# A change to a kernel

A Trainium2 kernel in raw Bass. Each change is traced through the code before it is run; then its result is given, and at the end why.

## The inputs

From the reference program:

~~~python
kernel_name = 'mk_prb_d1_jaxref_r8_91d995'
~~~

The reference program's inputs, by name, type and shape:

~~~text
L0_attn_x: float32 [2, 1024, 128]
L0_attn_qkv_w: float32 [384, 128]
L0_attn_qkv_b: float32 [384]
L0_attn_out_w: float32 [128, 128]
L0_attn_out_b: float32 [128]
L0_ffn_Wqkv: float32 [6, 128, 3072]
L0_ffn_q_scale: float32 [6, 64]
L0_ffn_k_scale: float32 [6, 64]
L0_ffn_Wo: float32 [6, 1024, 128]
L0_ffn_ln_g: float32 [6, 128]
L0_ffn_ln_b: float32 [6, 128]
L0_ffn_W1: float32 [6, 128, 682]
L0_ffn_b1: float32 [6, 682]
L0_ffn_W2: float32 [6, 341, 128]
L0_ffn_b2: float32 [6, 128]
~~~

## The kernel

This version passes the check below. Parts that the changes do not touch are left out, as marked.

~~~python
from contextlib import ExitStack
import concourse.bass as bass
from concourse import mybir
F32 = mybir.dt.float32
BF16 = mybir.dt.bfloat16
I32 = mybir.dt.int32
ALU = mybir.AluOpType
ACT = mybir.ActivationFunctionType
AX = mybir.AxisListType
ds = bass.ds
P = 128
BANK = 512
EPS = 1e-5
B, T = 2, 1024
TOK = B * T
TILES = TOK // P
HEADS, HD = 16, 8
K_TOP = int(0.7 * T)
FILL = -10000.0
GROUPS = B * HEADS
QT = T // P
HALF = QT // 2
KBLK = T // P
UNITS = GROUPS * QT
SC = 2.0 ** -40
EXP_SCALE = HD ** -0.5 / SC
# ... lines 27 to 29 left out
LANE = 32
# ... lines 31 to 35 left out
class Steps:
    def __init__(self, eng, sem, base=0):
        self.eng, self.sem, self.base, self.n = eng, sem, base, 0
    def did(self, ins):
        self.n += 1
        ins.then_inc(self.sem, 1)
    def wait(self):
        self.eng.wait_ge(self.sem, self.base + self.n)
def front(nc, ctx, A, M):
    sem = lambda n: ctx.enter_context(nc.semaphore(n))
    ps = M["ps"]
    with ExitStack() as own:
# ... lines 48 to 89 left out
        s_r = sem("front_rests")
# ... lines 91 to 97 left out
        with nc.Block() as block:
# ... lines 99 to 218 left out
            def _(act):
# ... lines 220 to 226 left out
                for g in range(G):
                    act.wait_ge(s_qk, 2 * g + 2)
                    nc.scalar.activation(col(M["q_t"], g), bank(g), ACT.Identity, bias=bqs[:], scale=SC).then_inc(s_qke, 1)
                    nc.scalar.activation(col(M["k_t"], g), bank(4 + g), ACT.Identity, bias=bk[:],
                                         accum_out=k_sum[:, g // 2, g % 2:g % 2 + 1]).then_inc(s_qke, 1)
# ... lines 232 to 251 left out
def topk_attention(nc, ctx, M):
    ps = M["ps"]
# ... lines 254 to 264 left out
    s_pv = sem("products_ready")
# ... lines 266 to 272 left out
    with ExitStack() as own:
        sb = lambda n, s, d=F32: own.enter_context(nc.sbuf_tensor(n, s, d))
# ... lines 275 to 277 left out
        S = sb("scores", [P, 2, QT, T])
        drop = sb("drops", [P, QT, T], BF16)
        Y = sb("near", [P, 2, T], I32)
        ET = sb("exps_t_a", [P, 2, KBLK, P])
# ... lines 282 to 296 left out
        below = sb("below", [P, GROUPS, QT], I32)
        top8 = sb("top8", [P, GROUPS, QT, 8])
        kth = sb("kth", [P, GROUPS, QT])
# ... lines 300 to 302 left out
        bad, nxt = S[:, 0, 0, 0:UNITS], S[:, 0, 0, UNITS:2 * UNITS]
        rden = S[:, 0, 1, 0:UNITS].rearrange("p (t h) -> p t h", h=HEADS)
# ... lines 305 to 314 stand in the diff
            for j in tiles:
                i = QT * n + j
                if i >= 2:
                    pe.wait_ge(s_ev, i - 1)
                for h in range(2):
                    mm = nc.tensor.matmul(ps[:, BANK * (2 * (j % 2) + h):BANK * (2 * (j % 2) + h + 1)],
                                          qs[:, n % SLOTS, P * j:P * (j + 1)],
                                          ks[:, n % SLOTS, BANK * h:BANK * (h + 1)], start=True, stop=True)
                mm.then_inc(s_sc, 1)
        def masked_t(pe, n, j):
            i = QT * n + j
            pe.wait_ge(s_mk, i + 1)
            for h in range(2):
                if i >= 1:
                    pe.wait_ge(s_ex, 2 * i + h - 1)
                for c in range(4 * h, 4 * h + 4):
# ... lines 331 to 333 left out
                    mm = nc.tensor.matmul(out, drop[:, j, P * c:P * (c + 1)], M["minus_i"][:], start=False, stop=True)
                mm.then_inc(s_st, 1)
        def pv(pe, n, j):
# ... lines 337 to 343 left out
            for c in range(KBLK):
                lane = LANE * (c % 4)
                mm = nc.tensor.matmul(ps[lane:lane + LANE, o:o + P], M["vh"][:, n % 2, c, :], ET[:, j % 2, c, :],
                                      start=(c < 4), stop=(c >= 4))
            mm.then_inc(s_pv, 1)
        def lane_sums(pe, n, half):
            pe.wait_ge(s_po, 2 * n + half + 1)
            for q in range(4):
                o = BANK * (6 + half) + 16 * q
                mm = nc.tensor.matmul(ps[:, o:o + HD + 1], part[:, half, P * q:P * (q + 1)], M["lanes"][:],
                                      start=True, stop=True)
            mm.then_inc(s_pt, 1)
        def pe_period(pe, n):
            for what, j in PE_PLAN:
                if what == SCORES and within(n + 2):
                    scores(pe, n + 2, (j,))
                elif what == MASKED and within(n - 1):
# ... lines 361 to 368 stand in the diff
                act.wait_ge(s_th, 3 * n + k)
            for j in tiles:
# ... lines 371 to 378 left out
                nc.scalar.activation(junk_a[:, j % 2, :], S[:, g, j, :], ACT.Sign, bias=at,
                                     accum_out=cnt[:, g, k, j:j + 1]).then_inc(s_ct, 1)
# ... lines 381 to 385 left out
        def exps(act, n, j):
            i = QT * n + j
            if i >= 2:
                act.wait_ge(s_pv, i - 1)
            for h in range(2):
                act.wait_ge(s_st, 2 * i + h + 1)
                nc.scalar.activation(ET[:, j % 2, 4 * h:4 * h + 4, :], ps[:, BANK * (4 + h):BANK * (5 + h)], ACT.Exp,
                                     scale=EXP_SCALE).then_inc(s_ex, 1)
        def products_out(act, n, half):
            act.wait_ge(s_pv, QT * n + 4 * half + 4)
# ... lines 396 to 403 stand in the diff
                tiles = tuple(range(done[what], done[what] + m))
                done[what] += m
                if what in (ONE, TWO, THREE) and within(n + 1):
                    count(act, n + 1, what, tiles)
                elif what == DIST and within(n + 1):
                    distances(act, n + 1, tiles)
                elif what == EXP and within(n - 1):
# ... lines 411 to 414 left out
        def evacuate(dve, n, j):
# ... lines 416 to 418 left out
            V.tensor_scalar(S[:, n % 2, j, :], ps[:, 2 * BANK * (j % 2):2 * BANK * (j % 2 + 1)], 1.0, None,
                            ALU.mult, ALU.max, accum_out=mx[:, n, j:j + 1]).then_inc(s_ev, 1)
# ... lines 421 to 450 left out
        def exact_count(dve, n):
            g = n % 2
            for j in range(QT):
# ... lines 454 to 458 left out
                V.tensor_scalar(junk_d[:, j % 4, :], S[:, g, j, :], 0.0, None, ALU.is_ge, ALU.add,
                                accum_out=num[:, g, j:j + 1]).then_inc(s_num, 1)
# ... lines 461 to 539 left out
        def marks(dve, st):
# ... lines 541 to 567 left out
            for b in range(B):
                half = slice(UNITS // B * b, UNITS // B * (b + 1))
# ... lines 570 to 572 left out
        def normalise(dve, st):
# ... lines 574 to 579 left out
            for b in range(B):
                half = slice(QT * b, QT * (b + 1))
# ... lines 582 to 584 left out
        with nc.Block() as block:
            @block.gpsimd
            def _(pool):
                def v_head(n):
                    if n >= 2:
                        pool.wait_ge(s_pv, QT * (n - 1))
# ... lines 591 to 596 left out
            def _(sp):
# ... lines 598 to 608 left out
                            sp.dma_start(ks[row:row + HD, n % SLOTS, :], M["k_parts"][head, k, tokens]).then_inc(ready, 16)
                for n in range(GROUPS):
# ... lines 611 to 617 stand in the diff
                for n in range(-2, GROUPS + 1):
                    act_period(act, n)
            @block.vector
            def _(dve):
                st = Steps(dve, s_v)
                for n in range(-2, GROUPS + 2):
                    dve_period(dve, st, n)
                normalise(dve, st)
def repair(nc, M):
    ps = M["ps"]
    V = nc.vector
# ... lines 629 to 631 left out
    with ExitStack() as own:
        sb = lambda n, s, d=F32: own.enter_context(nc.sbuf_tensor(n, s, d))
# ... lines 634 to 636 left out
        before, before_f = sb("marks_before", [1, UNITS], I32), sb("marks_before_f", [1, UNITS])
        qr, vr = sb("q_unit", [P, P]), sb("v_unit", [P, KBLK, HD + 1])
        S, W, X, E = (sb(n, [P, T]) for n in ("r_scores", "r_left", "r_sparse", "r_exps"))
# ... lines 640 to 648 left out
        s_e = sem("r_exps_ready")
        s_t = sem("r_turned")
        s_te = sem("r_turned_out")
        s_pv = sem("r_products")
# ... lines 653 to 664 left out
                        eng.sem_inc(M["passed"], 1)
                    eng.sem_inc(M["passed"], 1)
            with eng.Else():
                eng.sem_inc(M["passed"], 1)
            eng.sem_inc(M["passed"], 1)
# ... lines 670 to 733 left out
                        dve.sem_inc(M["passed"], 1)
# ... lines 735 to 741 left out
                        dve.sem_inc(M["passed"], 1)
                        V.max(t8[:], W[:]).then_inc(s_d, 1)
                        dve.wait_ge(s_d, DVE_STEPS * k + 2 * i + 3)
                        dve.sem_inc(M["passed"], 1)
# ... lines 746 to 780 left out
BH, BD = 16, 64
INNER = BH * BD
WIN = 32
PAIRS = BH // 2
# ... lines 785 to 787 left out
MASKED = -1e30
# ... lines 789 to 791 left out
def local_transformer(nc, ctx, A, M):
    ps = M["ps"]
    sem = lambda n: ctx.enter_context(nc.semaphore(n))
    xa, xb = M["xa"], M["xb"]
    V = nc.vector
    with ExitStack() as own:
        sb = lambda n, s, d=F32: own.enter_context(nc.sbuf_tensor(n, s, d))
# ... lines 799 to 804 left out
        scales = sb("qk_scales", [P, 4, BD])
        V_SLOTS = 4
        rot = sb("rotary", [P, 4, QT, BD])
        rot_l = sb("rotary_scaled", [P, 4, QT, BD])
        mask = sb("masks", [P, QT, 2 * WIN])
        unseen = sb("masks_added", [P, QT, 2 * WIN], BF16)
# ... lines 811 to 819 stand in the diff
        vt = sb("v_tok", [P, V_SLOTS, 2, 512])
        v2 = sb("v_windows", [P, 2, 4, 512])
        inside = sb("has_window_before", [P, QT])
        rq = sb("rnorm_q_scaled", [P, 2, BH])
        less = sb("less_max", [P, BH])
        pe_ = sb("exps_b", [P, BH, 2 * WIN])
        pt = sb("exps_t", [P, PAIRS, P])
        cn = sb("ctx_b", [P, PAIRS, 2, BD])
        ct = sb("ctx_bt", [P, PAIRS, P])
        mxb, sumb, rsum = (sb(n, [P, BH]) for n in ("max_b", "sum_b", "rsum_b"))
# ... lines 830 to 842 left out
        s_q = sem("b_qk_projected")
        s_v = sem("b_v_projected")
        s_sq = sem("b_squared")
        s_qn = sem("b_qk_normed")
        s_r = sem("b_q_rotated")
        s_sin = sem("b_k_sin_ready")
        s_rk = sem("b_k_rotated")
        s_f = sem("b_ring_filled")
        s_c = sem("b_ring_emptied")
# ... lines 852 to 854 left out
        s_un = sem("b_masks_added_ready")
        s_e = sem("b_exps")
        s_v2 = (sem("b_v_windows_ready_even"), sem("b_v_windows_ready_odd"))
        s_pv = sem("b_pv")
        s_co = sem("b_ctx")
        s_y = sem("b_out_projected")
        s_yo = sem("b_attention_added")
        s_1 = sem("b_dve_norm_steps")
# ... lines 863 to 874 left out
        s_ge = sem("b_gelu")
        s_h = sem("b_hidden")
        s_o = sem("b_mlp_out")
# ... lines 878 to 880 left out
        CREDIT = 12
        V2_CREDIT = 768
# ... lines 883 to 889 stand in the diff
        def steady(table, step, what, t):
            return table[what, t] if isinstance(t, int) else table[what, 5] + step * (t - 5)
        def emptied(l, what, t, i):
            return 160 * l + steady(PLACE, 10, what, t) + i + 1 + CREDIT
# ... lines 894 to 900 stand in the diff
        def periods(eng, l, prologue, period, epilogue):
# ... lines 902 to 912 stand in the diff
        LATE = G - 1
        norm_bank = lambda g: cols(ps, g if g < LATE else 4)
        def within(t):
            return not isinstance(t, int) or 0 <= t < TILES
        with nc.Block() as block:
            @block.sync
            def _(sp):
# ... lines 920 to 926 stand in the diff
                    sp.dma_start(w_qkv[:], A["b_wqkv"][ds(l, 1)].rearrange("l p n -> (l p) n")).then_inc(s_wq, 16)
                    sp.dma_start(scales[:], A["b_scales"][ds(l, 1)].rearrange("l p a d -> (l p) a d")).then_inc(s_sc, 16)
                def weights_out(l):
                    sp.dma_start(w_o[:], A["b_wo"][ds(l, 1)].rearrange("l p c n -> (l p) c n")).then_inc(s_wo, 16)
                def weights_mlp(l):
                    for t, a in ((w1, "b_w1"), (w2, "b_w2"), (b1, "b_b1"), (vecs, "b_vecs")):
                        src = A[a][ds(l, 1)]
                        src = src.rearrange("l p c n -> (l p) c n") if a == "b_w2" else src.rearrange("l p n -> (l p) n")
                        sp.dma_start(t[:], src).then_inc(s_wf, 16)
                def v_windows(l, t1, p):
                    n = TILES * l + t1
                    sp.wait_ge(s_pv, n + 1)
                    sp.sem_inc(M["passed"], 1)
                    sp.wait_ge(s_c, emptied(l, V_, t1, 1))
                    for par in range(2):
                        for w in range(4):
# ... lines 943 to 946 left out
                            sp.dma_start(v2[lo + WIN:lo + 2 * WIN, p, w:w + 1, :], src).then_inc(s_v2[p], 16)
                            sp.dma_start(v2[lo:lo + WIN, p, w:w + 1, :], old).then_inc(s_v2[p], 16)
# ... lines 949 to 955 left out
                def period(l, t, p):
                    if within(t + 2):
                        v_windows(l, t + 2, p)
                def section(l):
                    periods(sp, l, prologue, period, lambda l: None)
                    sp.sem_inc(M["passed"], 1)
                    nxt = (l + 1) % DEPTH
                    sp.wait_ge(s_v, 4 + 2 * TILES * (l + 1))
                    sp.sem_inc(M["passed"], 1)
                    sp.wait_ge(s_rot, 4 * (l + 1))
                    sp.sem_inc(M["passed"], 1)
                    weights_attention(nxt)
                    sp.wait_ge(s_y, TILES * (l + 1))
                    sp.sem_inc(M["passed"], 1)
                    weights_out(nxt)
                    sp.wait_ge(s_fo, G + G * (l + 1))
                    sp.sem_inc(M["passed"], 1)
# ... lines 973 to 979 left out
            def _(pool):
# ... lines 981 to 985 left out
                def rotated_k(l, t1):
                    n = TILES * l + t1
                    pool.wait_ge(s_qn, 2 * n + 4)
# ... lines 989 to 1002 stand in the diff
                def period(l, t, p):
                    if within(t + 2):
                        rotated_k(l, t + 2)
                def section(l):
                    pool.wait_ge(s_sc, 16 * (l + 1))
                    pool.wait_ge(s_yo, TILES * l + 1)
                    for i in range(4):
                        nc.gpsimd.tensor_tensor(rot_l[:, i], rot[:, i], scales[:, ds(i, 1), :].to_broadcast([P, QT, BD]),
# ... lines 1011 to 1014 left out
                    for g in range(G):
# ... lines 1016 to 1018 left out
                        pool.sem_inc(M["passed"], 1)
                        nc.gpsimd.tensor_scalar(cols(xs, g), cols(xc, g), vecs[:, 0:1], vecs[:, 1:2],
                                                ALU.mult, ALU.add).then_inc(s_xn, 1)
                layers(pool, section)
            @block.tensor
# ... lines 1024 to 1040 stand in the diff
                                         start=True, stop=True).then_inc(s_v, 1)
                def turn(l, t, kind, src, halves=(0, 1)):
                    for i in halves:
                        free(l, kind, t, i)
# ... lines 1045 to 1056 stand in the diff
                        at = BANK * (6 + h % 2) + 64 * (h // 2)
                        for w in range(4):
                            mm = nc.tensor.matmul(ps[WIN * w:WIN * (w + 1), at:at + 64], left(half, h // 2, w),
                                                  right(half, h // 2, w), start=start, stop=True,
                                                  skip_group_check=not start)
                    return mm
                def scores(l, t, p):
# ... lines 1064 to 1066 left out
                    for r in range(2):
                        nc.tensor.matmul(ps[:, BANK * (6 + r):BANK * (7 + r)], ident_b[:],
                                         unseen[:, ds(t % QT, 1), :].to_broadcast([P, PAIRS, 2 * WIN]),
                                         start=True, stop=False, skip_group_check=True)
                    pe.wait_ge(s_c, emptied(l, TK_, t, 1))
# ... lines 1072 to 1095 stand in the diff
                    mm.then_inc(s_y, 1)
                def mean(l, g):
                    pe.wait_ge(s_x, 2 * G * l + 2 * g + 2)
                    nc.tensor.matmul(norm_bank(g), M["mean_w"][:], cols(xs, g), start=True, stop=True).then_inc(s_mean, 1)
                def variance(l, g):
# ... lines 1101 to 1122 stand in the diff
                            mean(l, g)
# ... lines 1124 to 1143 stand in the diff
                    periods(pe, l, prologue, period, epilogue)
                    pe.wait_ge(s_wf, 64 * (l + 1))
                    pe.wait_ge(s_sd, G * l + LATE)
# ... lines 1147 to 1155 left out
                def up(l, g):
                    pe.wait_ge(s_xn, G * l + g + 1)
                    for c, (o, m) in enumerate(CH):
                        pe.wait_ge(s_ge, 3 * (G * l + g) + c + 1)
                        nc.tensor.matmul(ps[0:m, BANK * (1 + c):BANK * (2 + c)], w1[:, DI + o:DI + o + m], cols(xs, g),
                                         start=True, stop=True).then_inc(s_g, 1)
                        pe.wait_ge(s_h, 3 * (G * l + g) + c + 1)
                        nc.tensor.matmul(ps[0:m, BANK * (5 + c):BANK * (6 + c)], w1[:, o:o + m], cols(xs, g),
                                         start=True, stop=True).then_inc(s_a, 1)
                def down(l, g):
                    pe.wait_ge(s_fo, G + G * l + g)
                    for c, (o, m) in enumerate(CH):
                        pe.wait_ge(s_h, 3 + 3 * (G * l + g) + c + 1)
                        mm = nc.tensor.matmul(ps[:, 0:BANK], w2[0:m, c, :], hid[0:m, g % 2, c, :],
                                              start=(c == 0), stop=(c == 2))
                    mm.then_inc(s_o, 1)
                layers(pe, section)
            @block.scalar
            def _(act):
                def stage(l, t1, p1):
                    n = TILES * l + t1
                    b, at = tile_at(t1)
                    act.wait_ge(s_v, 2 * n + 2)
                    for lo, sh in ((0, 1), (64, 0)):
                        src = xa[lo:lo + 64, ds(b, 1), ds(at + sh, P)].rearrange("p b t -> p (b t)")
                        nc.scalar.copy(xst[lo:lo + 64, p1, :], src).then_inc(s_xst, 1)
                def halo(l, t, p):
                    n = TILES * l + t
                    act.wait_ge(s_s, n + 1)
                    if isinstance(t, int) and t == 0:
                        act.wait_ge(s_c, 160 * l + CREDIT)
                    else:
                        act.wait_ge(s_c, emptied(l, TK_, t - 1, 1))
                    act.sem_inc(M["passed"], 1)
                    nc.scalar.activation(k_t[:, p, :, 0:WIN], k_t[:, 1 - p, :, P:P + WIN], ACT.Identity,
                                         scale=inside[:, ds(t % QT, 1)]).then_inc(s_halo, 1)
                def out_of_ring(i, dst):
                    nc.scalar.activation(dst, ring(i), ACT.Identity).then_inc(s_c, 1)
                def squares(l, t, i):
                    n = TILES * l + t
                    if i == 0 and not (isinstance(t, int) and t == 0):
                        act.wait_ge(s_1, N_STEPS * n - N_STEPS + 4)
                        act.sem_inc(M["passed"], 1)
                    act.wait_ge(s_q, 2 * n + i + 1)
                    nc.scalar.activation(sq[:, BH * i:BH * (i + 1), :], ps[:, 2 * BANK * i:2 * BANK * (i + 1)],
                                         ACT.Square).then_inc(s_sq, 1)
                def v_out(l, t, p, halves=(0, 1)):
                    n = TILES * l + t
                    act.wait_ge(s_v2[p], 128 * (n - p) - 256 + V2_CREDIT)
                    act.wait_ge(s_v2[1 - p], 128 * (n + p) - 256 + V2_CREDIT)
                    for i in halves:
                        act.wait_ge(s_v, 4 + 2 * n + i + 1)
                        out_of_ring(i, vt[:, ds(t % V_SLOTS, 1), i, :])
                def turned_out(l, t, what, dst, halves=(0, 1)):
                    for i in halves:
                        act.wait_ge(s_f, filled(l, what, t, i))
                        out_of_ring(i, dst(slice(4 * i, 4 * i + 4)))
                def exps(l, t, p):
                    act.wait_ge(s_sub, TILES * l + t + 1)
                    act.sem_inc(M["passed"], 1)
# ... lines 1216 to 1255 stand in the diff
                def epilogue(l):
                    turned_out(l, TILES - 1, CT_, lambda c: ct[:, c, :])
                def section(l):
                    act.wait_ge(s_fo, G * (l + 1))
                    periods(act, l, prologue, period, epilogue)
# ... lines 1261 to 1268 left out
                def shifted(l, g):
                    b, at = g * BANK // T, g * BANK % T
                    act.wait_ge(s_yo, TILES * l + 4 * g + 5)
# ... lines 1272 to 1280 left out
                def gelus(l, g):
                    for c, (o, m) in enumerate(CH):
                        act.wait_ge(s_g, 3 * (G * l + g) + c + 1)
                        act.wait_ge(s_h, 3 * (G * l + g) + c + 1)
                        nc.scalar.activation(gel[0:m, c, :], ps[0:m, BANK * (1 + c):BANK * (2 + c)], ACT.Gelu,
                                             bias=b1[0:m, 3 + c:4 + c]).then_inc(s_ge, 1)
                act.wait_ge(s_const, 3)
                act.wait_ge(s_un, 4)
                layers(act, section)
            @block.vector
            def _(dve):
                def norms(l, t1, p1):
# ... lines 1293 to 1297 left out
                    st.wait()
                    st.did(V.tensor_scalar(ss[:], ss[:], 1e-24, None, ALU.max))
                    st.wait()
                    st.did(V.tensor_scalar(yr[:].bitcast(I32), ss[:].bitcast(I32), -0.5, RSQRT_BITS, ALU.mult, ALU.add))
                    st.did(V.tensor_scalar(a_half[:], ss[:], -0.5, None, ALU.mult))
                    st.wait()
                    for _ in range(3):
                        st.did(V.tensor_tensor(tr[:], yr[:], yr[:], ALU.mult))
                        st.wait()
                        st.did(V.tensor_tensor(tr[:], tr[:], a_half[:], ALU.mult))
# ... lines 1308 to 1344 stand in the diff
                    st.wait()
                    V.scalar_tensor_tensor(out=less[:], in0=mxb[:], scalar=-1.0, in1=rq[:, p, :],
                                           op0=ALU.mult, op1=ALU.mult).then_inc(s_sub, 1)
                def row_sums(l, t):
# ... lines 1349 to 1355 stand in the diff
                    dve.wait_ge(s_2, S_STEPS * (n + 1))
                    dve.wait_ge(s_pv, 2 + n + 1)
                    for r in range(2):
                        ins = V.tensor_tensor(
                            cn[:, :, r, :], ps[:, BANK * (6 + r):BANK * (7 + r)].rearrange("p (c e) -> p c e", e=BD),
                            rsum[:].rearrange("p (c r) -> p r c", r=2)[:, r, :].unsqueeze(2).to_broadcast([P, PAIRS, BD]),
                            ALU.mult)
                    ins.then_inc(s_co, 1)
                def added(l, t):
                    n = TILES * l + t
                    b, at = tile_at(t)
                    dve.wait_ge(s_y, n + 1)
                    x = lambda s: s[:, ds(b, 1), ds(at + 1, P)].rearrange("p b t -> p (b t)")
# ... lines 1369 to 1394 stand in the diff
                def section(l):
                    dve.wait_ge(s_rot, 4 * (l + 1))
                    periods(dve, l, prologue, period, epilogue)
# ... lines 1398 to 1415 left out
                def hidden(l, g):
                    dve.wait_ge(s_o, G * l + g + 1)
                    for c, (o, m) in enumerate(CH):
                        dve.wait_ge(s_ge, 3 + 3 * (G * l + g) + c + 1)
                        dve.wait_ge(s_a, 3 * (G * l + g) + c + 1)
                        V.scalar_tensor_tensor(out=hid[0:m, g % 2, c, :], in0=ps[0:m, BANK * (5 + c):BANK * (6 + c)],
                                               scalar=b1[0:m, c:c + 1], in1=gel[0:m, c, :],
                                               op0=ALU.add, op1=ALU.mult).then_inc(s_h, 1)
# ... lines 1424 to 1435 left out
def join(nc, A, M, out):
    ps = M["ps"]
    V = nc.vector
    with ExitStack() as own:
        sb = lambda n, s: own.enter_context(nc.sbuf_tensor(n, s, F32))
        sem = lambda n: own.enter_context(nc.semaphore(n))
        x0, w, bias = sb("x_again", [P, TOK]), sb("w_out_a", [P, P]), sb("b_out_a", [P, 1])
        ct, y = sb("ctx_a_t", [P, TOK]), sb("y", [P, TOK])
        s_ld, s_t, s_te, s_y, s_1, s_out = (sem(n) for n in (
            "join_loads", "join_turned", "join_turned_out", "join_projected", "join_added", "join_stores"))
        col = lambda t, g: t[:, BANK * g:BANK * (g + 1)]
        with nc.Block() as block:
# ... lines 1448 to 1456 left out
            def _(pe):
                for g in range(G):
                    for t in range(4 * g, 4 * g + 4):
                        mm = nc.tensor.transpose(ps[:, P * t:P * (t + 1)], M["ctx"][:, t, :], M["ident"][:])
# ... lines 1461 to 1481 left out
def build(nc, A, out):
    with ExitStack() as ctx:
        sb = lambda n, s, d=F32: ctx.enter_context(nc.sbuf_tensor(n, s, d))
        M = {
            "ps": ctx.enter_context(nc.psum_tensor("ps", [P, 8 * BANK], F32)),
# ... lines 1487 to 1489 left out
        M["passed"] = ctx.enter_context(nc.semaphore("waits_passed"))
        with ExitStack() as own:
# ... lines 1492 to 1496 left out
            with ExitStack() as early:
                se = lambda n, s, d=F32: early.enter_context(nc.sbuf_tensor(n, s, d))
                M.update({
# ... lines 1500 to 1502 left out
                    "parts": early.enter_context(nc.semaphore("parts_ready")),
# ... lines 1504 to 1515 left out
    half = np.arange(0, BD, 2, dtype=f)
# ... lines 1517 to 1521 left out
    scale = (base[None, :] ** power[:, None]).astype(f)
# ... lines 1523 to 1572 left out
~~~

## The check

Each version is built for the chip and then run in the instruction-level simulator with its race detector on. The run must end, and the outputs must be finite and agree with the reference within bounds. A version can fail by a data race, a semaphore race, a deadlock, NaN or inf, wrong values, a read of memory that it has not written, or a refusal by the build. The simulator fills memory that was never written with NaN and refuses most reads of bytes that still belong to an earlier tile. The race detector takes semaphore waits and drains, with what follows from them, as order. Queue order serves between TensorE's matmuls and transposes, except in the row-tile case below; on another engine it does not order a compute instruction's write after an earlier compute instruction's read, whatever the distance. It also counts as data races, when nothing orders them, two engines on one PSUM bank and 32-partition quadrant, reads included; two matmuls from different row tiles of one tiling mode into one bank and quadrant; and two Pool instructions in which different Q7 cores both read or both write the same 16 partitions, the cores being counted from each operand's start partition. A wait on an engine's compute instruction covers its earlier compute instructions. Most reads of SBUF or PSUM bytes last written under another tensor's name are refused, padding included.

## Change 1, to the kernel above

~~~diff
--- before.py
+++ after.py
@@ -305,10 +305,10 @@
         V = nc.vector
         within = lambda n: 0 <= n < GROUPS
         SCORES, MASKED, WITH_V, SUMS = range(4)
-        PE_PLAN = ((MASKED, 0), (SCORES, 0), (SCORES, 1), (MASKED, 1), (WITH_V, 0), (MASKED, 2), (WITH_V, 1), (MASKED, 3),
-                   (WITH_V, 2), (MASKED, 4), (WITH_V, 3), (SUMS, 0), (SCORES, 2), (SCORES, 3), (MASKED, 5), (WITH_V, 4),
+        PE_PLAN = ((MASKED, 0), (SUMS, 1), (SCORES, 0), (SCORES, 1), (MASKED, 1), (WITH_V, 0), (MASKED, 2), (WITH_V, 1), (MASKED, 3),
+                   (WITH_V, 2), (MASKED, 4), (WITH_V, 3), (SCORES, 2), (SUMS, 0), (SCORES, 3), (MASKED, 5), (WITH_V, 4),
                    (SCORES, 4), (MASKED, 6), (WITH_V, 5), (SCORES, 5), (SCORES, 6), (MASKED, 7), (WITH_V, 6),
-                   (SCORES, 7), (WITH_V, 7), (SUMS, 1))
+                   (SCORES, 7), (WITH_V, 7))
         def scores(pe, n, tiles):
             if tiles[0] == 0:
                 pe.wait_ge(s_qk[n % SLOTS], 32 * SPLIT * SPLIT * (n // SLOTS + 1))
@@ -361,8 +361,8 @@
                     masked_t(pe, n - 1, j)
                 elif what == WITH_V and within(n - 1):
                     pv(pe, n - 1, j)
-                elif what == SUMS and within(n - 1):
-                    lane_sums(pe, n - 1, j)
+                elif what == SUMS and within(n - 1 - j):
+                    lane_sums(pe, n - 1 - j, j)
         def count(act, n, k, tiles):
             b, h, g = n // HEADS, n % HEADS, n % 2
             if k > 0 and tiles[0] == 0:
@@ -396,8 +396,8 @@
             nc.scalar.activation(part[:, half, :], ps[:, BANK * (6 + half):BANK * (7 + half)],
                                  ACT.Identity).then_inc(s_po, 1)
         ONE, TWO, THREE, DIST, EXP, OUT = range(6)
-        PLAN = ((ONE, 6), (EXP, 1), (ONE, 2), (EXP, 1), (TWO, 6), (EXP, 1), (TWO, 2), (EXP, 1), (OUT, 1), (THREE, 6),
-                (EXP, 1), (THREE, 2), (EXP, 1), (DIST, 3), (EXP, 1), (DIST, 3), (EXP, 1), (DIST, 2), (OUT, 1))
+        PLAN = ((ONE, 6), (EXP, 1), (ONE, 2), (EXP, 1), (TWO, 6), (EXP, 1), (TWO, 2), (EXP, 1), (THREE, 3), (OUT, 1),
+                (THREE, 3), (EXP, 1), (THREE, 2), (EXP, 1), (DIST, 3), (EXP, 1), (DIST, 3), (EXP, 1), (DIST, 2), (OUT, 1))
         def act_period(act, n):
             done = [0] * 6
             for what, m in PLAN:
@@ -611,7 +611,7 @@
                     stacks(n)
             @block.tensor
             def _(pe):
-                for n in range(-2, GROUPS + 1):
+                for n in range(-2, GROUPS + 2):
                     pe_period(pe, n)
             @block.scalar
             def _(act):
@@ -811,9 +811,11 @@
         ident_b = sb("ident_bf16", [P, P], BF16)
         xst = sb("x_tile", [P, 2, P])
         sq = sb("squares", [P, 2 * BH, BD])
-        qk = sb("qk_normed", [P, 2 * BH, BD])
-        rc = sb("qk_cos", [P, 2 * BH, BD])
-        rs = sb("qk_sin", [P, 2 * BH, BD])
+        kn = sb("k_normed", [P, BH, BD])
+        rc = sb("k_cos", [P, BH, BD])
+        rs = sb("k_sin", [P, BH, BD])
+        rq_cos, rq_sin = sb("q_cos", [P, BH, BD]), sb("q_sin", [P, BH, BD])
+        q_rot = sb("q_rotated", [P, 2, BH, BD])
         ss, a_half, yr, tr = (sb(n, [P, 2 * BH]) for n in ("sum_sq", "neg_half", "rnorm", "newton"))
         q_t = sb("q_tt", [P, PAIRS, P])
         k_t = sb("k_tt", [P, 2, PAIRS, WIN + P])
@@ -883,7 +885,7 @@
         V_, CT_, PT_, TQ_, TK_ = "v", "ctx turned", "probs turned", "q turned", "k turned"
         USES = [(V_, 0), (V_, 1), (TQ_, 0), (TK_, 0)]
         for n_ in range(TILES + 1):
-            in_period = ((CT_, n_ - 1), (V_, n_ + 2), (PT_, n_), (TQ_, n_ + 1), (TK_, n_ + 1))
+            in_period = ((CT_, n_ - 1), (PT_, n_), (TQ_, n_ + 1), (TK_, n_ + 1), (V_, n_ + 2))
             USES += [(what, t) for what, t in in_period if 0 <= t < TILES]
         PLACE = {use: 2 * i for i, use in enumerate(USES)}
         FILLS = {use: 2 * i for i, use in enumerate(u for u in USES if u[0] != V_)}
@@ -894,7 +896,7 @@
         def filled(l, what, t, i):
             return 8 * TILES * l + steady(FILLS, 8, what, t) + i + 1 + 2
         H2 = BD // 2
-        N_STEPS, S_STEPS = 3 + 13 + 1, 2
+        N_STEPS, S_STEPS = 3 + 13 + 1, 3
         def layers(eng, section):
             with eng.Fori(0, DEPTH) as l:
                 section(l)
@@ -902,11 +904,11 @@
             prologue(l)
             period(l, 0, 0)
             period(l, 1, 1)
-            with eng.Fori(0, TILES // 2 - 2) as i:
+            with eng.Fori(0, TILES // 2 - 3) as i:
                 period(l, 2 * i + 2, 0)
                 period(l, 2 * i + 3, 1)
-            period(l, TILES - 2, 0)
-            period(l, TILES - 1, 1)
+            for t in range(TILES - 4, TILES):
+                period(l, t, t % 2)
             epilogue(l)
         cols = lambda t, g: t[:, BANK * g:BANK * (g + 1)]
         EARLY = range(G - 1)
@@ -920,7 +922,7 @@
                 sp.dma_start(rot[:], A["b_rot"]).then_inc(s_fix, 16)
                 sp.dma_start(mask[:], A["b_mask"]).then_inc(s_fix, 16)
                 for s, k in ((s_v, 4), (s_qn, 2), (s_c, CREDIT), (s_yo, 1), (s_co, 1), (s_fo, G), (s_s, 2),
-                             (s_f, 2), (s_pv, 2), (s_h, 3), (s_ge, 3), (s_o, 2), (s_e, 1),
+                             (s_f, 2), (s_pv, 2), (s_h, 3), (s_ge, 3), (s_o, 2), (s_e, 2),
                              (s_v2[0], V2_CREDIT), (s_v2[1], V2_CREDIT)):
                     sp.sem_inc(s, k)
                 def weights_attention(l):
@@ -989,14 +991,14 @@
                     if not (isinstance(t1, int) and t1 == 0):
                         pool.wait_ge(s_rk, n)
                         pool.wait_ge(s_f, filled(l, TK_, t1 - 1, 1))
-                    nc.gpsimd.tensor_tensor(rc[:, BH:, :], qk[:, BH:, :],
+                    nc.gpsimd.tensor_tensor(rc[:], kn[:],
                                             rot_l[:, 2, ds(t1 % QT, 1), :].to_broadcast([P, BH, BD]), ALU.mult).then_inc(s_sin, 1)
                     for a in range(2):
                         nc.gpsimd.tensor_tensor(
-                            rs[:, BH:, H2 * a:H2 * (a + 1)], qk[:, BH:, H2 * (1 - a):H2 * (2 - a)],
+                            rs[:, :, H2 * a:H2 * (a + 1)], kn[:, :, H2 * (1 - a):H2 * (2 - a)],
                             rot_l[:, 3, ds(t1 % QT, 1), H2 * a:H2 * (a + 1)].to_broadcast([P, BH, H2]), ALU.mult).then_inc(s_sin, 1)
                     pool.wait_ge(s_sin, 3 * n + 3)
-                    nc.gpsimd.tensor_tensor(rs[:, BH:, :], rs[:, BH:, :], rc[:, BH:, :], ALU.add).then_inc(s_rk, 1)
+                    nc.gpsimd.tensor_tensor(rs[:], rs[:], rc[:], ALU.add).then_inc(s_rk, 1)
                 def prologue(l):
                     rotated_k(l, 0)
                     rotated_k(l, 1)
@@ -1024,17 +1026,15 @@
             def _(pe):
                 def free(l, what, t, i):
                     pe.wait_ge(s_c, emptied(l, what, t, i) - 2)
-                def project(l, t1, p1, between=lambda i: None):
+                def project(l, t1, p1, which):
                     n = TILES * l + t1
                     pe.wait_ge(s_xst, 2 * n + 2)
-                    for i in range(4):
-                        if i % 2 == 0:
-                            pe.wait_ge(s_qn, 2 * n + i // 2 + 1)
+                    pe.wait_ge(s_qn, 2 * n + which + 1)
+                    for i in (2 * which, 2 * which + 1):
                         mm = nc.tensor.matmul(ps[:, BANK * i:BANK * (i + 1)], xst[:, p1, :],
                                               w_qkv[:, BANK * i:BANK * (i + 1)], start=True, stop=True)
-                        if i % 2:
-                            mm.then_inc(s_q, 1)
-                            between(i // 2)
+                    mm.then_inc(s_q, 1)
+                def project_v(l, t1, p1):
                     for i in range(2):
                         free(l, V_, t1, i)
                         nc.tensor.matmul(ring(i), xst[:, p1, :], w_qkv[:, QK + BANK * i:QK + BANK * (i + 1)],
@@ -1045,12 +1045,19 @@
                         for c in range(4):
                             mm = nc.tensor.transpose(ring(i)[:, P * c:P * (c + 1)], src(4 * i + c), M["ident"][:])
                         mm.then_inc(s_f, 1)
-                def turn_q(l, t):
+                def turn_q(l, t, p):
                     pe.wait_ge(s_r, TILES * l + t + 1)
-                    turn(l, t, TQ_, lambda c: rs[:, 2 * c:2 * c + 2, :])
-                def turn_k(l, t, halves=(0, 1)):
+                    turn(l, t, TQ_, lambda c: q_rot[:, p, 2 * c:2 * c + 2, :])
+                def turn_k(l, t):
                     pe.wait_ge(s_rk, TILES * l + t + 1)
-                    turn(l, t, TK_, lambda c: rs[:, BH + 2 * c:BH + 2 * c + 2, :], halves)
+                    turn(l, t, TK_, lambda c: rs[:, 2 * c:2 * c + 2, :])
+                def turn_probs(l, t):
+                    if within(t - 1):
+                        pe.wait_ge(s_yo, TILES * l + t + 1)
+                    for i in range(2):
+                        pe.wait_ge(s_e, 2 + 2 * (TILES * l + t) + i + 1)
+                        pe.sem_inc(M["passed"], 1)
+                        turn(l, t, PT_, lambda c: pe_[:, 2 * c:2 * c + 2, :], (i,))
                 def windows(left, right, heads=range(BH), start=True):
                     for h in heads:
                         half = slice(64 * (h % 2), 64 * (h % 2) + 64)
@@ -1072,24 +1079,21 @@
                     pe.sem_inc(M["passed"], 1)
                     windows(lambda half, c, w: q_t[half, c, WIN * w:WIN * (w + 1)],
                             lambda half, c, w: k_t[half, p, c, WIN * w:WIN * (w + 2)], start=False).then_inc(s_s, 1)
-                def probs_v(l, t, p, *between):
+                def probs_v(l, t, p):
                     n = TILES * l + t
                     pe.wait_ge(s_v2[p], 128 * (n - p) + 256 + V2_CREDIT)
-                    pe.wait_ge(s_c, emptied(l, PT_, t, 1))
-                    pe.sem_inc(M["passed"], 1)
-                    cuts = (0, BH // 2, 3 * BH // 4, BH) if between else (0, BH)
-                    for i in range(len(cuts) - 1):
+                    for i in range(2):
+                        pe.wait_ge(s_c, emptied(l, PT_, t, i))
+                        pe.sem_inc(M["passed"], 1)
                         mm = windows(lambda half, c, w: pt[half, c, WIN * w:WIN * (w + 1)],
-                                     lambda half, c, w: v2[half, p, w, 64 * c:64 * (c + 1)], range(cuts[i], cuts[i + 1]))
-                        if i < len(between):
-                            between[i]()
+                                     lambda half, c, w: v2[half, p, w, 64 * c:64 * (c + 1)],
+                                     range(BH // 2 * i, BH // 2 * (i + 1)))
                     mm.then_inc(s_pv, 1)
                 def turn_ctx(l, t, halves=(0, 1)):
                     pe.wait_ge(s_co, TILES * l + t + 2)
                     turn(l, t, CT_, lambda c: cn[:, c, :, :], halves)
-                def project_out(l, t, last):
+                def project_out(l, t):
                     pe.wait_ge(s_c, emptied(l, CT_, t, 1))
-                    pe.wait_ge(s_c, emptied(l, *last, 0))
                     for c in range(PAIRS):
                         mm = nc.tensor.matmul(ring(0)[:, 0:P], w_o[:, c, :], ct[:, c, :],
                                               start=(c == 0), stop=(c == PAIRS - 1))
@@ -1101,22 +1105,22 @@
                     pe.wait_ge(s_xq, G * l + g + 1)
                     nc.tensor.matmul(norm_bank(g), M["mean_w"][:], cols(xq, g), start=True, stop=True).then_inc(s_var, 1)
                 def prologue(l):
-                    project(l, 0, 0)
-                    project(l, 1, 1)
-                    turn_q(l, 0)
+                    for t in range(2):
+                        project(l, t, t, 0)
+                        project(l, t, t, 1)
+                        project_v(l, t, t)
+                    turn_q(l, 0, 0)
                     turn_k(l, 0)
+                    project(l, 2, 0, 0)
+                    project(l, 2, 0, 1)
                 def period(l, t, p):
                     scores(l, t, p)
-                    def ctx_half(i):
-                        if within(t - 1):
-                            if i == 0:
-                                pe.wait_ge(s_yo, TILES * l + t)
-                            turn_ctx(l, t - 1, (i,))
-                    if within(t + 2):
-                        project(l, t + 2, p, ctx_half)
-                    else:
-                        ctx_half(0)
-                        ctx_half(1)
+                    if within(t - 1):
+                        pe.wait_ge(s_yo, TILES * l + t)
+                        turn_ctx(l, t - 1)
+                        project_out(l, t - 1)
+                    if within(t + 3):
+                        project(l, t + 3, 1 - p, 0)
                     if isinstance(t, int) and t == TILES - 2:
                         pe.wait_ge(s_qn, 2 * TILES * (l + 1) + 2)
                         for g in EARLY:
@@ -1124,20 +1128,19 @@
                     if isinstance(t, int) and t == TILES - 1:
                         for g in EARLY:
                             variance(l, g)
-                    pe.wait_ge(s_e, TILES * l + t + 2)
-                    turn(l, t, PT_, lambda c: pe_[:, 2 * c:2 * c + 2, :])
+                    turn_probs(l, t)
+                    probs_v(l, t, p)
                     if within(t + 1):
-                        turn_q(l, t + 1)
-                        probs_v(l, t, p, lambda: turn_k(l, t + 1, (0,)), lambda: turn_k(l, t + 1, (1,)))
-                    else:
-                        probs_v(l, t, p)
-                    if within(t - 1):
-                        project_out(l, t - 1, (TK_, t + 1) if within(t + 1) else (PT_, t))
+                        turn_q(l, t + 1, 1 - p)
+                        turn_k(l, t + 1)
+                    if within(t + 2):
+                        project_v(l, t + 2, p)
+                    if within(t + 3):
+                        project(l, t + 3, 1 - p, 1)
                 def epilogue(l):
                     pe.wait_ge(s_yo, TILES * (l + 1))
                     turn_ctx(l, TILES - 1)
-                    project_out(l, TILES - 1, (CT_, TILES - 1))
-                pe.wait_ge(s_un, 2)
+                    project_out(l, TILES - 1)
                 def section(l):
                     pe.wait_ge(s_wq, 16 * (l + 1))
                     pe.wait_ge(s_wo, 16 * (l + 1))
@@ -1216,40 +1219,43 @@
                     for h in range(BH):
                         at = BANK * (6 + h % 2) + 2 * WIN * (h // 2)
                         ins = nc.scalar.activation(pe_[:, h, :], ps[:, at:at + 2 * WIN], ACT.Exp, bias=less[:, h:h + 1],
-                                                   scale=rq[:, p, h:h + 1], accum_out=sumb[:, h:h + 1])
-                    ins.then_inc(s_e, 1)
+                                                   scale=rq[:, p, h:h + 1])
+                        if h % (BH // 2) == BH // 2 - 1:
+                            ins.then_inc(s_e, 1)
                 def qk_out(l, t, p):
                     turned_out(l, t, TQ_, lambda c: q_t[:, c, :])
                     turned_out(l, t, TK_, lambda c: k_t[:, p, c, WIN:])
                 def prologue(l):
                     halo(l, 0, 0)
+                    stage(l, 0, 0)
+                    stage(l, 1, 1)
                     for t in range(2):
-                        stage(l, t, t)
                         squares(l, t, 0)
                         squares(l, t, 1)
                         v_out(l, t, t)
+                    stage(l, 2, 0)
                     qk_out(l, 0, 0)
+                    squares(l, 2, 0)
                 def period(l, t, p):
+                    if within(t + 2):
+                        squares(l, t + 2, 1)
                     if within(t + 1):
                         halo(l, t + 1, 1 - p)
-                    if within(t + 2):
-                        stage(l, t + 2, p)
+                    if within(t + 3):
+                        stage(l, t + 3, 1 - p)
                     if isinstance(t, int) and t == TILES - 2:
                         for g in EARLY:
                             shifted(l, g)
                     if within(t - 1):
-                        turned_out(l, t - 1, CT_, lambda c: ct[:, c, :], (0,))
-                    if within(t + 2):
-                        squares(l, t + 2, 0)
+                        turned_out(l, t - 1, CT_, lambda c: ct[:, c, :])
                     exps(l, t, p)
-                    if within(t - 1):
-                        turned_out(l, t - 1, CT_, lambda c: ct[:, c, :], (1,))
-                    if within(t + 2):
-                        squares(l, t + 2, 1)
-                        v_out(l, t + 2, p)
                     turned_out(l, t, PT_, lambda c: pt[:, c, :])
+                    if within(t + 3):
+                        squares(l, t + 3, 0)
                     if within(t + 1):
                         qk_out(l, t + 1, 1 - p)
+                    if within(t + 2):
+                        v_out(l, t + 2, p)
                     if not within(t + 2):
                         for g in EARLY:
                             (squared if t == TILES - 2 else deviation)(l, g)
@@ -1308,37 +1314,41 @@
                         st.wait()
                         st.did(V.scalar_tensor_tensor(out=yr[:], in0=tr[:], scalar=1.5, in1=yr[:], op0=ALU.add, op1=ALU.mult))
                         st.wait()
+                    assert st.n == N_STEPS - 1, st.n
+                def scaled_q(l, t1, p1):
+                    st = Steps(dve, s_1, N_STEPS * (TILES * l + t1))
+                    st.n = N_STEPS - 1
+                    st.wait()
                     st.did(V.tensor_scalar(rq[:, p1, :], yr[:, 0:BH], QK_SCALE, None, ALU.mult))
-                    assert st.n == N_STEPS, st.n
                 def normed_k(l, t1):
                     n = TILES * l + t1
                     if not (isinstance(t1, int) and t1 == 0):
                         dve.wait_ge(s_rk, n)
                     dve.wait_ge(s_1, N_STEPS * n + 16)
-                    V.tensor_tensor(qk[:, BH:, :], ps[:, 2 * BANK:4 * BANK].rearrange("p (h e) -> p h e", e=BD),
+                    V.tensor_tensor(kn[:], ps[:, 2 * BANK:4 * BANK].rearrange("p (h e) -> p h e", e=BD),
                                     yr[:, BH:].unsqueeze(2).to_broadcast([P, BH, BD]), ALU.mult).then_inc(s_qn, 1)
-                def rotated_q(l, t1):
+                def rotated_q(l, t1, p1):
                     n = TILES * l + t1
                     st = Steps(dve, s_1, N_STEPS * n)
                     q = ps[:, 0:2 * BANK].rearrange("p (h e) -> p h e", e=BD)
                     dve.wait_ge(s_sq, 2 * n + 1)
-                    st.did(V.tensor_tensor(rc[:, 0:BH, :], q, rot_l[:, 0, ds(t1 % QT, 1), :].to_broadcast([P, BH, BD]),
-                                           ALU.mult))
-                    if not (isinstance(t1, int) and t1 == 0):
-                        dve.wait_ge(s_f, filled(l, TQ_, t1 - 1, 1))
+                    st.did(V.tensor_tensor(rq_cos[:], q, rot_l[:, 0, ds(t1 % QT, 1), :].to_broadcast([P, BH, BD]), ALU.mult))
                     for a in range(2):
                         st.did(V.tensor_tensor(
-                            rs[:, 0:BH, H2 * a:H2 * (a + 1)], q[:, :, H2 * (1 - a):H2 * (2 - a)],
+                            rq_sin[:, :, H2 * a:H2 * (a + 1)], q[:, :, H2 * (1 - a):H2 * (2 - a)],
                             rot_l[:, 1, ds(t1 % QT, 1), H2 * a:H2 * (a + 1)].to_broadcast([P, BH, H2]), ALU.mult))
                     st.wait()
                     dve.sem_inc(s_qn, 1)
-                    V.tensor_tensor(rs[:, 0:BH, :], rs[:, 0:BH, :], rc[:, 0:BH, :], ALU.add).then_inc(s_r, 1)
+                    if not (isinstance(t1, int) and t1 < 2):
+                        dve.wait_ge(s_f, filled(l, TQ_, t1 - 2, 1))
+                        dve.sem_inc(M["passed"], 1)
+                    V.tensor_tensor(q_rot[:, p1, :, :], rq_sin[:], rq_cos[:], ALU.add).then_inc(s_r, 1)
                 def row_max(l, t, p):
                     n = TILES * l + t
                     st = Steps(dve, s_2, S_STEPS * n)
                     by_bank = lambda v: v.rearrange("p (c r) -> p r c", r=2)
                     dve.wait_ge(s_s, 2 + n + 1)
-                    dve.wait_ge(s_e, n + 1)
+                    dve.wait_ge(s_e, 2 * n + 2)
                     st.did(V.tensor_reduce(by_bank(mxb[:]),
                                            ps[:, BANK * 6:BANK * 8].rearrange("p (r c e) -> p r c e", r=2, e=2 * WIN),
                                            AX.X, ALU.max))
@@ -1349,7 +1359,9 @@
                     n = TILES * l + t
                     st = Steps(dve, s_2, S_STEPS * n)
                     st.n = 1
-                    dve.wait_ge(s_e, n + 2)
+                    dve.wait_ge(s_e, 2 * n + 4)
+                    st.did(V.tensor_reduce(sumb[:], pe_[:], AX.X, ALU.add))
+                    st.wait()
                     st.did(V.reciprocal(rsum[:], sumb[:]))
                 def context(l, t):
                     n = TILES * l + t
@@ -1369,26 +1381,28 @@
                     V.tensor_tensor(x(xb), x(xa), ring(0)[:, 0:P], ALU.add).then_inc(s_yo, 1)
                 def prologue(l):
                     for t in range(2):
-                        rotated_q(l, t)
+                        rotated_q(l, t, t)
                         norms(l, t, t)
+                        scaled_q(l, t, t)
                         normed_k(l, t)
                 def period(l, t, p):
                     row_max(l, t, p)
                     if within(t + 2):
-                        rotated_q(l, t + 2)
-                    row_sums(l, t)
+                        rotated_q(l, t + 2, p)
+                    if within(t - 1):
+                        added(l, t - 1)
                     if within(t + 2):
                         norms(l, t + 2, p)
+                        normed_k(l, t + 2)
                     elif t == TILES - 2:
                         for g in EARLY:
                             centred(l, g)
                     else:
                         rstd(l, 0)
+                    row_sums(l, t)
+                    if within(t + 2):
+                        scaled_q(l, t + 2, p)
                     context(l, t)
-                    if within(t + 2):
-                        normed_k(l, t + 2)
-                    if within(t - 1):
-                        added(l, t - 1)
                 def epilogue(l):
                     rstd(l, 1)
                     added(l, TILES - 1)
~~~

### Trace

1. Hunks in order.
 - PE_PLAN: (SUMS,1) moves from the end to second place, and (SCORES,2) goes ahead of (SUMS,0). Sums use `n - 1 - j`. Banks 6 and 7, `part`, `s_po`, `s_pt`.
 - ACT PLAN: OUT moves behind the first three THREE tiles. The PE range grows to GROUPS + 2.
 - `qk` becomes `kn`; `rc`, `rs` are halved; new `rq_cos`, `rq_sin`, `q_rot`.
 - USES puts V last in a period. S_STEPS is 3, the middle loop is one pair shorter, the credit of `s_e` is 2.
 - Pool: k rotation on the new names.
 - PE: `project` split, `project_v`, `turn_probs` by halves, `probs_v` by halves, new period order, `wait_ge(s_un, 2)` removed.
 - ACT: `accum_out` removed, two `s_e` increments, half 0 of the squares and stage a tile earlier.
 - DVE: `scaled_q` split off, two-slot `q_rot`, `sumb` by reduction, `added` and `normed_k` earlier.

2. Lane sums. `lane_sums(pe, n - 1 - j, j)` gives (0,1) at period 2 and (31,1) at period 33, the extra trip; every other entry there fails `within`. `s_pt` order stays (0,0),(0,1),(1,0). Can `part[:, 1]` be overwritten early? `products_out(n-1, 1)` waits on `s_pv` of `pv(n-1, 7)`, which PE issues after (SUMS,1) of n-2, so the read is covered. For half 0, the OUT in period n waits for `pv(n-1, 3)`, behind SUMS 0 of n-2. Closed.

3. OUT position. Four EXP entries precede it, so `pv` 0 to 3 can run. It now also sits behind `act.wait_ge(s_th, 3 * n + k)`, while (SUMS,0) holds back (SCORES,3). Whether DVE issues that threshold before it needs score tile 3, and where it collects the sums, is in `dve_period`, which is left out. The pv waits protecting bank 7 are left out too. The printed lines show no cycle: SCORES 2 has gone ahead of SUMS 0.

4. Ring table. PLACE: V0=0, V1=2, TQ0=4, TK0=6, PT0=8, TQ1=10, TK1=12, V2=14, CT0=16, PT1=18. V5=44, and V in steps of 10 reaches V15=144; CT14=154, PT15=156, CT15=158; total 160. ACT empties CT(t-1), PT(t), TQ, TK(t+1), V(t+2), the same order, and PE fills so. Is `steady` valid in the dynamic loop? It now covers t=2..11, so V reaches 13 and `within(t+3)` at most 14; periods 12 to 15 are static. FILLS gives TQ1=6, TQ2=14; the odd one, TQ0=0, is used in `rotated_q` only with integer t1=2. Agrees.

5. `project_out` on `ring(0)`. It waits for both CT halves emptied, then writes bank 4. The next writer is PT(t) half 0, guarded by `pe.wait_ge(s_yo, TILES * l + t + 1)`: credit 1 plus `added(t-1)`. For t=1 that is 2, met by `added(0)`. DVE reads bank 4 while ACT has no pending ring read there. Closed.

6. `xst`. `stage(t+3, 1-p)` waits `s_v` ≥ 2(t+3)+2 = 4+2(t+2), meaning `project_v(t+1)` is done, the last reader of that slot. For tile 2 it needs 6, met by V0. Closed.

7. Banks 0 to 3. `project(t+3, ., 0)` waits `s_qn` ≥ 2(t+3)+1, the value after `rotated_q(t+2)` has waited for its three PSUM reads; that already waited on `s_sq` 2n+1, so `squares(.,0)` is read. Part 1 waits one higher, after `normed_k(t+2)`, whose `s_1` wait follows `norms`; its wait on the second square is in left-out lines. Square order stays (2,0),(2,1),(3,0), and `squares(3,0)` waits 17*3-17+4=38, the sum of squares of tile 2. At t=14 the means wait for all `s_qn`. Closed.

8. DVE counts. `rotated_q` gives 3 and `norms` 13, so the assert at 16 holds; `scaled_q` makes 17. `s_2`: row_max 1, row_sums 2, total 3, as S_STEPS. Is `rq[:, p]` overwritten while `exps(t)` reads it? `row_sums` waits `s_e` ≥ 2n+4 first, both halves of exps(t). Does row_max see the `scaled_q` result? Its own `st.wait()` on `s_2` covers earlier DVE work, also at t=15. `yr` is rewritten only after later `s_1` waits. Closed.

9. `q_rot`. Tile t1 writes slot p1 after TQ(t1-2) was filled; PE reads after `s_r`. `rq_cos` and `rq_sin` are written in full before the sum, with `st.wait()` between, and rewritten only after the waits in `norms`. Every new SBUF name is written before its first read. `kn` is rewritten only after `s_rk` n, and `rs` after `filled(TK, t1-1)`. All on legal engines: Pool touches only SBUF.

10. `s_e` and `pe_`. Credit 2, two per tile: PE waits 2+2n+i+1, row_max 2n+2, row_sums 2n+4, all consistent. exps(t+1) overwrites `pe_` after `s_sub` of row_max(t+1), behind the reduction, and after ACT itself emptied PT(t), so both readers are done. `sumb` is reduced over X from [P,16,64] to [P,16], the same sums. `probs_v` half i uses `pt` c = 4i..4i+3, just what PT half i filled; its first write to banks 6 and 7 follows an ACT copy behind all of exps(t). Closed.

11. The removed `s_un` wait. PE reads `ident_b` and `unseen` first in `scores(0)`, after prologue turns that waited on `s_c` values made by ACT, and ACT begins with `act.wait_ge(s_un, 4)`. Order still exists through ACT.

12. Cycle check, period t. DVE: row_max(t), rotated_q(t+2) (squares from period t-1), added(t-1) (PE project_out needs only CT emptied), norms (ACT's first act is squares(t+2,1), projected in PE period t-1), normed_k (rotated_k(t+1), whose TK(t) was filled in period t-1), then row_sums. PE's turn_probs needs added(t-1), ahead of row_sums. At t=15 `rstd(l, 0)` precedes row_sums; ACT's deviation needs variance, exps and PT(15), which need added(14), already past. No cycle.

13. Space: from 24 to 28 KiB per partition in these buffers, 4 KiB more; the total cannot be formed from the printed lines.

14. Weighing. No fault is established. The riskiest new access is the early `scaled_q` write to `rq`, closed by `dve.wait_ge(s_e, 2 * n + 4)`. What remains is the unseen DVE order against the moved sums, and space. The forecast is a pass.

Verdict before the run: it passes the check (chance of passing: 77 in 100).

### Result

The version passed the check. It also gave the right result on a Trainium2 chip.

## Why change 1 passed

A near version failed with a data race:

~~~text
RaceCondition: Single-core race (core 0)
WRITE(rnorm_q_scaled) without proper synchronization with prior op READ(rnorm_q_scaled) which is Activation instruction #1662, but this WRITE is only synchronized with Activation instructions through #1658.
Prior Instruction I-21565 : ACT Activation out=[dt.float32@exps_b_set:[[1024, 128], [1, 64]]] in=[dt.float32@ps_set+3072:[[4096, 128], [1, 64]], dt.float32@less_max_set:[[16, 128], [1, 1]], dt.float32@rnorm_q_scaled_set:[[32, 128], [1, 1]], 0] func=ActivationFunctionType.Exp 
[cut]
~~~

From that version to this one:

~~~diff
--- before.py
+++ after.py
@@ -1315,6 +1315,10 @@
                         st.did(V.scalar_tensor_tensor(out=yr[:], in0=tr[:], scalar=1.5, in1=yr[:], op0=ALU.add, op1=ALU.mult))
                         st.wait()
+                    assert st.n == N_STEPS - 1, st.n
+                def scaled_q(l, t1, p1):
+                    st = Steps(dve, s_1, N_STEPS * (TILES * l + t1))
+                    st.n = N_STEPS - 1
+                    st.wait()
                     st.did(V.tensor_scalar(rq[:, p1, :], yr[:, 0:BH], QK_SCALE, None, ALU.mult))
-                    assert st.n == N_STEPS, st.n
                 def normed_k(l, t1):
                     n = TILES * l + t1
@@ -1380,4 +1384,5 @@
                         rotated_q(l, t, t)
                         norms(l, t, t)
+                        scaled_q(l, t, t)
                         normed_k(l, t)
                 def period(l, t, p):
@@ -1396,4 +1401,6 @@
                         rstd(l, 0)
                     row_sums(l, t)
+                    if within(t + 2):
+                        scaled_q(l, t + 2, p)
                     context(l, t)
                 def epilogue(l):
~~~

The place most easily broken is the write of `rq[:, p1, :]` for tile t+2, into the slot that `exps(l, t, p)` on ACT reads as `scale=rq[:, p, h:h + 1]`. The change moves `norms(l, t + 2, p)` ahead of `row_sums`. In the near version the scaling was still the last instruction of `norms`, so DVE wrote the slot before its `s_e` wait.

The message names that pair: WRITE(rnorm_q_scaled) against ACT instruction #1662, an `Exp` reading `rnorm_q_scaled`, the write being ordered only behind ACT instructions through #1658.

In this version the write sits in `scaled_q`, which `period` calls after `row_sums(l, t)`. There `dve.wait_ge(s_e, 2 * n + 4)` is met only when both halves of `exps(t)` are done: credit 2 plus two increments per tile gives 2 + 2(n + 1) = 2n + 4. The kernel before the change was protected likewise: `row_sums`, with `dve.wait_ge(s_e, n + 2)`, stood before `norms`.

The deciding rule comes from the check and the message: a write must be ordered behind an earlier read on another engine. The skill's overview agrees that engines run in parallel and synchronise only through semaphores. The near version on a chip: not run.

The trace in hindsight. Step 8 decided it: `row_sums` waits for `s_e` at 2n+4 before `scaled_q`; step 14 rightly names that write as the riskiest.

Step 13 holds: "from 24 to 28 KiB per partition in these buffers". Before, `qk`, `rc`, `rs` held 3 × 8 = 24 KiB. Now `kn`, `rc`, `rs`, `rq_cos`, `rq_sin` take 5 × 4 = 20 KiB and `q_rot` 8 KiB: 28 KiB in all, so the sum itself is right and only the total stayed open.

Steps 2, 3 and 7 leaned on left-out lines. The result settles the threshold order in step 3 and the space doubt in step 13.

To carry over. When a producer is moved earlier on its engine, check each buffer it overwrites for readers on other engines, and find the wait that now stands between the last read and the write.
